# A change to a kernel

A Trainium2 kernel in raw Bass. Each change is traced through the code before it is run; then its result is given, and at the end why.

## The inputs

The reference program's inputs, by name, type and shape:

~~~text
L0_attn_hidden: float32 [16, 256, 128]
L0_attn_W_ctrl: float32 [128, 864]
L0_attn_b_ctrl: float32 [864]
L0_attn_W_block: float32 [64, 2, 2]
L0_attn_qconv_w: float32 [128, 4]
L0_attn_kconv_w: float32 [128, 4]
L0_attn_vconv_w: float32 [128, 4]
L0_attn_rms_m_w: float32 [8]
L0_attn_rms_v_w: float32 [128]
L0_attn_W_out: float32 [256, 128]
L0_attn_b_out: float32 [128]
L0_ffn_w_gate: float32 [352, 128]
L0_ffn_w_up: float32 [352, 128]
L0_ffn_w_down: float32 [128, 352]
~~~

## The kernel

This version passes the check below. Parts that the changes do not touch are left out, as marked.

~~~python
import concourse.bass as bass
from concourse import mybir
from contextlib import ExitStack
NB, NT, D = 16, 256, 128
NH, HD = 16, 8
F = 352
TAPS = 4
CT = 32
NC = NT // CT
NM = CT // 2
NTOK = NB * CT
NG = NTOK // 128
QB = 16
HH = 8
LO = D // HH
NZ = 6
# ... lines 17 to 19 left out
def build(nc, hidden, wcols, bcols, conv_rows, conv_cols, wblk, wffn_gate, wffn_up, wffn_down,
          wout, rmsm_col, rmsv_col, b_og, b_out, out, zscr, abscr, rscr):
# ... lines 22 to 24 left out
    with ExitStack() as ctx:
# ... lines 26 to 57 left out
        PQ = sb("PQ", [128, 2, NM, 128])
# ... lines 59 to 83 left out
        XNT = [sb(f"XNT{p}", [128, NB, CT]) for p in range(2)]
        Z = sb("Z", [128, NZ, NTOK])
# ... lines 86 to 90 left out
        LB = [sb(f"LB{p}", [128, LO, NZ, CT]) for p in range(2)]
        ABL = [sb(f"ABL{p}", [128, 4, CT]) for p in range(2)]
        SQ = sb("SQ", [128, LO, 2 * CT])
        ss, sr = sb("ss", [128, 2, 2 * CT]), sb("sr", [128, 2, 2 * CT])
        QK = [sb(f"QK{p}", [128, LO, 2, CT]) for p in range(2)]
        PR = sb("PR", [128, 2, LO, NM])
        CQ = sb("CQ", [128, 2, 2, NM])
        BC = [sb(f"BC{p}", [128, 2, 2, NM]) for p in range(2)]
        GA = [sb(f"GA{p}", [128, 2, NM]) for p in range(2)]
        A1B0 = sb("A1B0", [128, 2, NM])
        T1, T2 = sb("T1", [128, LO, NM]), sb("T2", [128, LO, NM])
        KH = [sb(f"KH{p}", [128, NM, 2, LO]) for p in range(2)]
        S = sb("S", [128, 2 * NM + 1, 2, HD, HD])
        MP = sb("MP", [128, 2, LO, HD])
        PD = sb("PD", [128, 2, 2, HD])
        DT = [sb(f"DT{p}", [128, NM, 2, LO]) for p in range(2)]
        OP = sb("OP", [128, 2, 128])
        OS = sb("OS", [128, 128])
        VP = sb("VP", [128, LO, 3])
        R = sb("R", [128, 2, NM, LO])
        TD = sb("TD", [128, NM, LO])
        RS = SQ[:, :, :].rearrange("q l t -> q (l t)")[:, 0:2 * NM * LO]
        rm, rq = sb("rm", [128, 64]), sb("rq", [128, 64])
        RO = [sb(f"RO{p}", [128, LO, CT]) for p in range(2)]
        VH = [sb(f"VH{p}", [128, HH, 3, CT]) for p in range(2)]
        PJ = [bank("PJ0"), bank("PJ1")]
        XT_B, GATE_B, UP_B, HT_B, M_B, V_B = (bank(n) for n in ("XT_B", "GATE_B", "UP_B", "HT_B", "M_B", "V_B"))
        R_B = XT_B
        VV = HT_B[:, 400:400 + NG]
        w_in, wf_in, cst, cv, cvd, cact, cact_d, wt_tr, wt_ev = (sem(n) for n in (
            "weights_loaded", "ffn_weights_loaded", "consts_set", "weights_ready", "weights_scaled", "weights_rounded", "setup_steps",
            "wt_transposed", "wt_copied"))
        x_in, xr_in, z_st, ro_st, oc_in, out_st = (sem(n) for n in (
            "x_loaded", "residual_loaded", "z_stored", "reads_stored", "outs_loaded", "out_stored"))
        lb_in = two("relaid_loaded")
        names = ("ln_stats ln_aggr ln_std ln_rstd xn_ready pj_done pj_evac f_evac n_ready f_ready sc_ready "
                 "rc_done sq_ready ss_ready st_ready ri_ready prepb cq_ready prod pred delta outer osum state gs "
                 "vprod vec reads rd_red rsq rms_sum rms_sd rms_inv vsq fin_m fin_v vsd vinv v2 sm outsum out_ready "
                 "qxd qxp xq_tr xqt gu sg hmul qhd qhp ht_tr ht dn gl gg og gt").split()
        s = {n: sem(n) for n in names}
        block = ctx.enter_context(nc.Block())
        def num(ch):
            return 2 * ch[0] + ch[1]
        def move(ch, d):
            return ch[0] + (ch[1] + d) // 2, (ch[1] + d) % 2
        def past(value):
            return not isinstance(value, int) or value > 0
# ... lines 138 to 144 stand in the diff
            for c in (0, 1):
                body((0, c), c)
            with eng.Fori(1, NC // 2 - 1) as i:
                body((i, 0), None)
                body((i, 1), None)
            for c in (NC - 2, NC - 1):
                body((c // 2, c % 2), c)
            after()
        def has(c, d):
            return c is None or 0 <= c + d < NC
        def bcast(ap, axis, n):
            shape = list(ap.shape)
            shape.insert(axis, n)
            return ap.unsqueeze(axis).broadcast_to(shape)
        hid_g = hidden.rearrange("(g l) t d -> l t g d", l=4)
        out_g = out.rearrange("(g l) t d -> l t g d", l=4)
        @block.sync
        def _(sp):
            def load_residual(ch):
                steps = steps_of(sp, ch)
                (n_out_ready,) = counts(sp, num(ch) + 1)
# ... lines 166 to 186 stand in the diff
                if past(n_vec):
# ... lines 188 to 195 stand in the diff
                (k, p), c = ch, num(ch)
                n_reads, n_vec, n_oc_in = counts(sp, 6 * c + 6, CT * c + CT, 32 * c)
                sp.wait_ge(s["reads"], n_reads)
                sp.wait_ge(s["vec"], n_vec)
                if past(n_oc_in):
                    sp.wait_ge(oc_in, n_oc_in)
                sp.dma_start(rscr[p, 0].rearrange("q l t -> q (l t)"), RO[p][:, :, :].rearrange("q l t -> q (l t)"))\
                    .then_inc(ro_st, 16)
                sp.dma_start(rscr[p, 1].rearrange("q (g e) t -> q g e t", e=2), VH[p][:, :, 0:2, :]).then_inc(ro_st, 16)
                n_ro_st, n_fin_v, n_vsq = counts(sp, 32 * c + 32, c, c)
                sp.wait_ge(ro_st, n_ro_st)
                if past(n_fin_v):
                    sp.wait_ge(s["fin_v"], n_fin_v)
                if past(n_vsq):
                    sp.wait_ge(s["vsq"], n_vsq)
                for n in range(2):
                    sp.dma_start(OC[:, n, :].rearrange("c (b t) -> c b t", t=CT),
                                 rscr[p, n].rearrange("(b h) l t -> (h l) b t", h=HH)).then_inc(oc_in, 16)
            def before():
                for dst, src in ((w_all[:, :], wcols), (b_all[:, :], bcols),
                                 (setup[:, 0:QKV * TAPS * 128], conv_rows.partition_broadcast(128)),
                                 (conv_col[:, :, :].rearrange("q n j -> q (n j)"), conv_cols),
                                 (blk[:, :, :].rearrange("q f e -> q (f e)"), wblk),
                                 (w_o[:, :, :], wout.rearrange("(n q) d -> q n d", q=128)),
                                 (rms_cols[:, 0:1], rmsm_col), (rms_cols[:, 1:2], rmsv_col),
                                 (bog_row[:, :], b_og), (bout_row[:, :], b_out)):
                    sp.dma_start(dst, src).then_inc(w_in, 16)
                sp.wait_ge(cst, 1)
                for n, w in enumerate((wffn_gate, wffn_up)):
                    for t in range(3):
                        r = min(128, F - 128 * t)
# ... lines 227 to 241 stand in the diff
                    store_z(move(ch, 2))
            def after():
                last = (NC // 2 - 1, 1)
                load_residual((NC // 2 - 1, 0))
                relay_reads(last)
                load_residual(last)
            run_chunks(sp, before, body, after)
        @block.gpsimd
        def _(pool):
            g = nc.gpsimd
            def quant_scaled(src, xh, rs, blocks, semaphore, value):
                return g.tensor_tensor(xh.rearrange("q (n b) -> q n b", b=QB), src.rearrange("q (n b) -> q n b", b=QB),
                                       bcast(rs, 2, QB), MUL).then_inc(semaphore, 1)
            def quant_round(xh, xm, sc, dsem, dval, psem, base, n):
                pool.wait_ge(dsem, dval)
                g.tensor_tensor(xh, xh, xm, ADD).then_inc(psem, 1)
                pool.wait_ge(psem, base + 2)
                g.tensor_tensor(xh, xh, xm, SUB).then_inc(psem, 1)
                pool.wait_ge(psem, base + 3)
            def x_scaled(ch):
                c, p = num(ch), ch[1]
                pool.wait_ge(s["qxd"], 6 * c + 4)
                if past(c):
                    pool.wait_ge(s["xq_tr"], c)
                quant_scaled(XN[p][:, :, :].rearrange("q g d -> q (g d)"), XH[:, :], xq_s[:, 3, :], 32, s["qxp"], 0)
            def x_round(ch):
                c = num(ch)
# ... lines 269 to 271 left out
            def h_scaled(ch):
                c = num(ch)
                pool.wait_ge(s["qhd"], 6 * c + 4)
                if past(NG * c):
                    pool.wait_ge(s["ht_tr"], NG * c)
                quant_scaled(HID[:, :], HH_[:, :], h_s[:, 3, :], 88, s["qhp"], 0)
# ... lines 278 to 292 left out
            def prepb_norm(ch):
# ... lines 294 to 296 left out
                if past(NM * (c - 1)):
                    pool.wait_ge(s["state"], NM * (c - 1))
                if past(6 * (c - 2) + 4):
                    pool.wait_ge(s["reads"], 6 * (c - 2) + 4)
                lb = LB[p][:, :, 0:2, :].rearrange("q (h i) n t -> q h i (n t)", i=HD)
# ... lines 302 to 309 left out
            def prepb_pair(ch):
# ... lines 311 to 322 left out
                v0, v1 = even(LB[p], 0, 2), odd(LB[p], 0, 2)
# ... lines 324 to 336 left out
            def state_slot(p, m):
                return 2 * NM if (p == 0 and m == 0) else NM * p + m
# ... lines 339 to 344 left out
            def reads_odd(ch):
                c, p = num(ch), ch[1]
                pool.wait_ge(s["state"], NM * c + NM)
                if past(2 * c):
                    pool.wait_ge(s["rd_red"], 2 * c)
                reads_times(ch, 1, 0, NM, NM * p + 1)
            def reads_even(ch):
                c, p = num(ch), ch[1]
                reads_times(ch, 0, 0, 1, state_slot(p, 0))
                reads_times(ch, 0, 1, NM, NM * p + 1)
                g.tensor_tensor(TD[:, :, :].rearrange("q m (h j) -> q m h j", j=HD),
                                DT[p][:, :, 0, :].rearrange("q m (h j) -> q m h j", j=HD),
                                bcast(BC[p][:, 1].rearrange("q h m -> q m h"), 3, HD), MUL).then_inc(s["reads"], 1)
            def reads_norm(ch):
                (k, p), c = ch, num(ch)
                pool.wait_ge(s["rms_inv"], c + 1)
                if past(32 * c):
                    pool.wait_ge(ro_st, 32 * c)
                for x in range(2):
                    g.tensor_tensor(RO[p][:, :, x:CT:2].rearrange("q (h j) m -> q m h j", j=HD),
                                    R[:, x].rearrange("q m (h j) -> q m h j", j=HD),
                                    bcast(rq[:, x * 32:x * 32 + 32].rearrange("q (m h) -> q m h", h=2), 3, HD),
                                    MUL).then_inc(s["reads"], 1)
            def angle_rest(ch):
                c = num(ch)
                pool.wait_ge(s["n_ready"], c + 1)
                if past(c):
                    pool.wait_ge(s["sc_ready"], c)
                g.tensor_tensor(YA[:, :], YA[:, :], YN[:, :], SUB).then_inc(s["f_ready"], 1)
# ... lines 374 to 381 stand in the diff
                pool.wait_ge(s["gl"], c + 1)
                pool.wait_ge(s["gt"], c + 1)
                if past(c):
                    pool.wait_ge(s["outsum"], c)
                g.tensor_tensor(GG[:, :], GL[:, :], GT[p][:, :], MUL).then_inc(s["gg"], 1)
            def finish(ch):
                (k, p), c = ch, num(ch)
                pool.wait_ge(s["sm"], c + 2)
                pool.wait_ge(s["gg"], c + 1)
                pool.wait_ge(xr_in, 64 * c + 64)
                g.tensor_tensor(SM[:, :], SM[:, :], GG[:, :], MUL).then_inc(s["outsum"], 1)
                pool.wait_ge(s["outsum"], c + 1)
                g.tensor_tensor(SM[:, :], SM[:, :], XR[:, :, :].rearrange("q g d -> q (g d)"), ADD)\
                    .then_inc(s["out_ready"], 1)
            def before():
                g.memset(wq_src[:, 0:768], 0.0).then_inc(cst, 1)
                g.memset(ident[:, :], 0.0).then_inc(cst, 1)
                g.memset(ones_row[:, :], 1.0).then_inc(cst, 1)
                g.memset(ones_col[:, :], 1.0).then_inc(cst, 1)
                g.memset(eps[:, 0:1], 1e-5).then_inc(cst, 1)
                g.memset(eps[:, 1:2], 1e-12).then_inc(cst, 1)
                g.memset(eps[:, 2:3], 1e-6).then_inc(cst, 1)
                g.memset(S[:, 2 * NM:2 * NM + 1], 0.0).then_inc(cst, 1)
                for p in range(2):
                    g.memset(VH[p][:, :, 2:3, :], 1.0).then_inc(cst, 1)
                g.memset(VH[1][:, :, 0:2, CT - 1:CT], 0.0).then_inc(cst, 1)
                for buffer, free in ((SM, out_st), (V2, s["sm"]), (XR[:, :, :].rearrange("q g d -> q (g d)"), s["out_ready"])):
# ... lines 409 to 414 left out
                                bcast(wq_s[:, 3, :], 2, QB), MUL).then_inc(cact, 1)
                pool.wait_ge(cvd, 6)
                g.tensor_tensor(wq_h[:, :], wq_h[:, :], wq_m[:, :], ADD).then_inc(cact, 1)
                pool.wait_ge(cact, 2)
                g.tensor_tensor(wq_h[:, :], wq_h[:, :], wq_m[:, :], SUB).then_inc(cact, 1)
                pool.wait_ge(cact, 3)
                g.tensor_tensor(wq_src[:, :].rearrange("q (n b) -> q n b", b=QB), wq_h[:, :].rearrange("q (n b) -> q n b", b=QB),
                                bcast(wq_s[:, 1, :], 2, QB), MUL).then_inc(cact, 1)
                angle_rest((0, 0))
                ret_cand((0, 0))
                prepb_norm((0, 0))
                prepb_pair((0, 0))
            def body(ch, c):
                nxt, nxt2, prv, prv2 = move(ch, 1), move(ch, 2), move(ch, -1), move(ch, -2)
                if c == 0:
                    angle_rest(nxt)
                x_scaled(ch)
                if has(c, -1):
                    reads_odd(prv)
                x_round(ch)
                if c == 0:
                    ret_cand(nxt)
                if has(c, -2):
                    finish(prv2)
                if has(c, -1):
                    reads_even(prv)
                if has(c, 2):
# ... lines 442 to 450 stand in the diff
                if has(c, 2):
                    ret_cand(nxt2)
                h_round(ch)
            def after():
                last = (NC // 2 - 1, 1)
                reads_odd(last)
                reads_even(last)
                finish((NC // 2 - 1, 0))
                reads_norm(last)
                gates(last)
                finish(last)
            run_chunks(pool, before, body, after)
        @block.scalar
        def _(act):
            a = nc.scalar
            def load_x(ch):
                steps = steps_of(act, ch)
                (n_xn_ready,) = counts(act, NG * num(ch))
                if past(n_xn_ready):
                    act.wait_ge(s["xn_ready"], n_xn_ready)
                for l in range(4):
                    act.dma_start(X[l * CT:(l + 1) * CT, :, :], hid_g[l, steps, :, :]).then_inc(x_in, 16)
            def ln_sqrt(ch):
                c, p = num(ch), ch[1]
                act.wait_ge(s["ln_aggr"], NG * c + NG)
                a.activation(ln_sd[p][:, :, 0], ln_mv[p][:, :, 1], ACT.Sqrt, bias=eps[:, 0:1]).then_inc(s["ln_std"], 1)
            def ln_normal(ch):
                (k, p), c = ch, num(ch)
                act.wait_ge(s["ln_rstd"], 2 * c + 2)
                if past(4 * (c - 2) + 1):
                    act.wait_ge(s["qxp"], 4 * (c - 2) + 1)
                if past(10 * (c - 2) + 1):
                    act.wait_ge(s["pj_done"], 10 * (c - 2) + 1)
                for t in range(NG):
                    a.activation(XN[p][:, t, :], X[:, t, :], ACT.Identity, bias=ln_sd[p][:, t, 2:3],
                                 scale=ln_sd[p][:, t, 1:2]).then_inc(s["xn_ready"], 1)
            def copy_xnt(ch):
                (k, p), c = ch, num(ch)
                if past(c - 1):
                    act.wait_ge(s["og"], c - 1)
                act.wait_ge(s["pj_done"], 10 * c + 1)
                a.activation(XNT[p][:, :, :], PJ[0][:, :].rearrange("q (b t) -> q b t", t=CT), ACT.Copy)\
                    .then_inc(s["pj_evac"], 1)
            def evac_qkv(ch, n, first=False):
# ... lines 495 to 501 stand in the diff
                if first:
                    t0 = TAPS - 1
                    for t in range(t0):
                        a.activation(dst[:, :, t], src[:, :, t], ACT.Silu, bias=conv_bias[:, n, TAPS - 1 - t:TAPS - t])
                a.activation(dst[:, :, t0:], src[:, :, t0:], ACT.Silu, bias=conv_bias[:, n, 0:1]).then_inc(s["pj_evac"], 1)
            def evac_cand(ch):
                c = num(ch)
                act.wait_ge(s["pj_done"], 10 * c + 3)
                if past(c):
                    act.wait_ge(s["rc_done"], c)
                a.activation(CAND[:, :], PJ[0][:, :], ACT.Silu, bias=b_all[:, 2:3]).then_inc(s["pj_evac"], 1)
            def evac_ang(ch):
                c = num(ch)
                act.wait_ge(s["pj_done"], 10 * c + 2)
                if past(c):
                    act.wait_ge(s["f_ready"], c)
                a.activation(YA[:, :], PJ[1][:, :], ACT.Identity, bias=ang_bias[:, :], scale=1.0 / TWO_PI)\
                    .then_inc(s["pj_evac"], 1)
            def sine(ch):
                c = num(ch)
                act.wait_ge(s["f_ready"], c + 1)
                if past(10 * c):
                    act.wait_ge(s["pj_done"], 10 * c)
                a.activation(YA[:, :], YA[:, :], ACT.Sin, scale=6.283185).then_inc(s["sc_ready"], 1)
            def evac_gates(ch):
                (k, p), c = ch, num(ch)
                act.wait_ge(s["pj_done"], 10 * c + 7)
                if past(2 * c):
                    act.wait_ge(s["f_evac"], 2 * c)
                if past(c):
                    act.wait_ge(s["rc_done"], c)
                a.activation(UPD[:, :], PJ[0][:, :], ACT.Sigmoid, bias=b_all[:, 0:1])
# ... lines 534 to 540 stand in the diff
                act.wait_ge(s["og"], c + 1)
                if past(c - 1):
                    act.wait_ge(s["gg"], c - 1)
# ... lines 544 to 550 stand in the diff
                    act.wait_ge(s["rms_sum"], c - 2)
                a.activation(SQ[:, :, :], LB[p][:, :, 0:2, :].rearrange("q l n t -> q l (n t)"), ACT.Square)\
                    .then_inc(s["sq_ready"], 1)
            def norms_sqrt(ch):
                c = num(ch)
                act.wait_ge(s["ss_ready"], c + 1)
                if past(14 * (c - 1) + 1):
                    act.wait_ge(s["prepb"], 14 * (c - 1) + 1)
                a.activation(sr[:, :, :], ss[:, :, :], ACT.Sqrt, bias=eps[:, 1:2]).then_inc(s["st_ready"], 1)
            def copy_xqt(ch):
                c = num(ch)
                act.wait_ge(s["xq_tr"], c + 1)
                if past(NG * c):
                    act.wait_ge(s["gu"], NG * c)
                a.activation(XQT[:, :], XT_B[:, :], ACT.Copy).then_inc(s["xqt"], 1)
            def silu_gate(ch, t):
                c = num(ch)
                act.wait_ge(s["gu"], NG * c + t + 1)
                if past(NG * c + t - 1):
                    act.wait_ge(s["hmul"], NG * c + t - 1)
                a.activation(SG[t % 2][:, :], GATE_B[:, 0:F], ACT.Silu).then_inc(s["sg"], 1)
            def copy_ht(ch, t):
                c = num(ch)
                act.wait_ge(s["ht_tr"], NG * c + t + 1)
                if past(NG * c + t - 1):
                    act.wait_ge(s["dn"], NG * c + t - 1)
                a.activation(HQT[t % 2][:, 0:2, :], HT_B[:, 0:256].rearrange("q (n d) -> q n d", d=128), ACT.Copy)
# ... lines 578 to 584 left out
            def reads_square(ch):
# ... lines 586 to 589 left out
                act.wait_ge(s["ss_ready"], min(c + 3, NC) if isinstance(c, int) else c + 3)
# ... lines 591 to 601 left out
            def vec_square(ch):
                (k, p), c = ch, num(ch)
                act.wait_ge(oc_in, 32 * c + 32)
                act.wait_ge(s["sm"], c + 1)
                a.activation(VSQ[:, :], OC[:, 1, :], ACT.Square, scale=D ** -0.5).then_inc(s["vsq"], 1)
            def vec_sqrt(ch):
                c = num(ch)
                act.wait_ge(s["fin_v"], c + 1)
                a.activation(v_s[:, 0, :], VV, ACT.Sqrt, bias=eps[:, 2:3]).then_inc(s["vsd"], 1)
            def vec_scale(ch):
                c = num(ch)
                act.wait_ge(s["vinv"], c + 1)
                act.wait_ge(s["sm"], c + 1)
                for t in range(NG):
                    ins = a.activation(V2[:, t * 128:(t + 1) * 128], V_B[:, t * 128:(t + 1) * 128], ACT.Copy,
                                       scale=v_s[:, 1, t:t + 1])
                ins.then_inc(s["v2"], 1)
            def store_out(ch):
                steps = steps_of(act, ch)
                (n_out_ready,) = counts(act, num(ch) + 2)
                act.wait_ge(s["out_ready"], n_out_ready)
                o = SM[:, :].rearrange("q (g d) -> q g d", g=NG)
                for l in range(4):
                    act.dma_start(out_g[l, steps, :, :], o[l * CT:(l + 1) * CT, :, :]).then_inc(out_st, 16)
            def before():
                load_x((0, 0))
                act.wait_ge(cst, 12)
                ln_sqrt((0, 0))
                ln_normal((0, 0))
# ... lines 631 to 636 stand in the diff
                evac_cand((0, 0))
                evac_qkv((0, 0), 0, first=True)
                evac_qkv((0, 0), 1, first=True)
                sine((0, 0))
                evac_qkv((0, 0), 2, first=True)
                evac_gates((0, 0))
                out_gate((0, 0))
                copy_xnt((0, 1))
                evac_ang((0, 1))
                evac_cand((0, 1))
                evac_qkv((0, 1), 0)
                squares((0, 0))
                norms_sqrt((0, 0))
                evac_qkv((0, 1), 1)
                evac_qkv((0, 1), 2)
                for n in range(2):
                    act.wait_ge(wt_tr, n + 1)
                    a.activation(w_gu[:, n, :], (GATE_B, UP_B)[n][:, 0:F], ACT.Copy).then_inc(wt_ev, 1)
                act.wait_ge(wt_tr, 3)
                a.activation(w_dn[:, 0:2, :], XT_B[:, 0:256].rearrange("q (n d) -> q n d", d=128), ACT.Copy)
                a.activation(w_dn[0:F - 256, 2, :], XT_B[0:F - 256, 256:384], ACT.Copy).then_inc(wt_ev, 1)
            def body(ch, c):
                nxt, nxt2, prv, prv2 = move(ch, 1), move(ch, 2), move(ch, -1), move(ch, -2)
# ... lines 660 to 667 stand in the diff
                    ln_sqrt(nxt2)
                    ln_normal(nxt2)
# ... lines 670 to 691 stand in the diff
                if has(c, -1):
                    copy_ht(prv, 1)
                if has(c, 2):
                    evac_qkv(nxt2, 2)
                silu_gate(ch, 3)
                if has(c, -1):
                    copy_ht(prv, 2)
                    copy_ht(prv, 3)
                    silu_down(prv)
                    reads_square(prv)
                if has(c, -2):
                    store_out(prv2)
                if has(c, 2):
                    sine(nxt2)
                if has(c, -1):
                    reads_sqrt(prv)
                if has(c, 2):
                    evac_gates(nxt2)
                if has(c, 1):
                    out_gate(nxt)
            def after():
                last, last2 = (NC // 2 - 1, 1), (NC // 2 - 1, 0)
                vec_square(last2)
                vec_sqrt(last2)
                vec_scale(last2)
                reads_square(last)
                reads_sqrt(last)
# ... lines 719 to 729 left out
        def _(dve):
# ... lines 731 to 781 left out
            def h_mul(ch, t):
                c = num(ch)
                dve.wait_ge(s["sg"], NG * c + t + 1)
                if past(4 * (c - 1) + 1):
                    dve.wait_ge(s["qhp"], 4 * (c - 1) + 1)
                v.tensor_tensor(HID[:, t * F:(t + 1) * F], SG[t % 2][:, :], UP_B[:, 0:F], MUL).then_inc(s["hmul"], 1)
            def sumsq(ch):
                c = num(ch)
                dve.wait_ge(s["sq_ready"], c + 1)
                if past(c):
                    dve.wait_ge(s["st_ready"], c)
                v.tensor_reduce(ss[:, :, :], SQ[:, :, :].rearrange("q (h i) t -> q h t i", i=HD), AX.X, ADD)\
                    .then_inc(s["ss_ready"], 1)
            def inv_norms(ch):
                c = num(ch)
                dve.wait_ge(s["st_ready"], c + 1)
                v.reciprocal(sr[:, :, :], sr[:, :, :]).then_inc(s["ri_ready"], 1)
            def pair_dots(ch):
                c = num(ch)
                dve.wait_ge(s["prepb"], 14 * c + 3)
                if past(14 * (c - 1) + 6):
                    dve.wait_ge(s["prepb"], 14 * (c - 1) + 6)
                v.tensor_reduce(CQ[:, :, :, :].rearrange("q x h m -> q (x h) m"),
                                PR[:, :, :, :].rearrange("q x (h i) m -> q (x h) m i", i=HD), AX.X, ADD)\
                    .then_inc(s["cq_ready"], 1)
            def angle_round(ch):
                c = num(ch)
                dve.wait_ge(s["pj_evac"], 8 * c + 2)
                if past(c):
                    dve.wait_ge(s["f_ready"], c)
                v.tensor_scalar(YN[:, :], YA[:, :], ROUND_INT, ROUND_INT, ADD, SUB).then_inc(s["n_ready"], 1)
            def rotations(ch):
# ... lines 814 to 820 stand in the diff
            def reads_meansq(ch):
                c = num(ch)
                dve.wait_ge(s["rsq"], c + 1)
                if past(c):
                    dve.wait_ge(s["rms_sd"], c)
                v.tensor_reduce(rm[:, :], RS[:, :].rearrange("q (n j) -> q n j", j=HD), AX.X, ADD)\
                    .then_inc(s["rms_sum"], 1)
            def reads_inv(ch):
                c = num(ch)
                dve.wait_ge(s["rms_sd"], c + 1)
                v.reciprocal(rq[:, :], rq[:, :]).then_inc(s["rms_inv"], 1)
            def vec_inv(ch):
                c = num(ch)
                dve.wait_ge(s["vsd"], c + 1)
                v.reciprocal(v_s[:, 1, :], v_s[:, 0, :]).then_inc(s["vinv"], 1)
            def final_sum(ch):
                c = num(ch)
                dve.wait_ge(s["v2"], c + 1)
                dve.wait_ge(s["fin_m"], c + 1)
                dve.wait_ge(out_st, 64 * c + 64)
                v.tensor_tensor(SM[:, :], M_B[:, :], V2[:, :], ADD).then_inc(s["sm"], 1)
            def vec_step(ch, t, part):
                (k, p), c = ch, num(ch)
                n = CT * c + t
                if part == 0:
                    if past(n):
                        dve.wait_ge(s["vec"], n)
                    prev = VH[1 - p][:, :, :, CT - 1] if t == 0 else VH[p][:, :, :, t - 1]
                    v.tensor_tensor(VP[:, :, :].rearrange("q (g e) f -> q g e f", e=2),
                                    LB[p][:, :, 3:6, t].rearrange("q (g e) f -> q g e f", e=2),
# ... lines 851 to 855 left out
            def pair_step(ch, m, fill):
                (k, p), c = ch, num(ch)
                n = NM * c + m
                qk, lb = QK[p], LB[p]
                slot = 2 * NM if (p == 0 and m == 0) else NM * p + m
# ... lines 861 to 886 left out
                if m == NM - 1:
                    if past(7 * (c - 1) + 3):
                        dve.wait_ge(s["reads"], 6 * (c - 1) + 3)
                for hl in range(2):
                    ins = v.scalar_tensor_tensor(S[:, NM * p + m + 1, hl].rearrange("q i j -> q (i j)"),
# ... lines 892 to 923 left out
                ln_aggregate((0, 1))
                ln_inverse((0, 1))
                dve.wait_ge(wf_in, 112)
                quant_scale(wq_src[:, :], wq_s, cvd, 0)
                dve.wait_ge(cact, 1)
                quant_magic(wq_h[:, :], wq_m[:, :], cvd, 0)
                angle_round((0, 0))
                rotations((0, 0))
                sumsq((0, 0))
                inv_norms((0, 0))
                pair_dots((0, 0))
            def body(ch, c):
                (k, p) = ch
                nxt, nxt2, prv, prv2 = move(ch, 1), move(ch, 2), move(ch, -1), move(ch, -2)
                def fill(m):
                    if c == 0:
                        if m == 0:
                            angle_round(nxt)
                        if m == 3:
                            rotations(nxt)
                    if m == 0 and has(c, 2):
                        ln_stats(nxt2)
                        dve.wait_ge(s["ln_stats"], NG * num(nxt2) + NG)
                    if m == 0:
                        x_scale(ch)
                    if has(c, 2):
                        if m == 0:
# ... lines 951 to 977 stand in the diff
                            reads_meansq(prv)
                        if m == 13:
                            reads_inv(prv)
                    if m == 12:
                        h_magic(ch)
                dve.wait_ge(s["prepb"], 14 * num(ch) + 14)
                if past(32 * (num(ch) - 1)):
                    dve.wait_ge(ro_st, 32 * (num(ch) - 1))
                for m in range(NM):
                    pair_step(ch, m, fill)
            def after():
                last, last2 = (NC // 2 - 1, 1), (NC // 2 - 1, 0)
                vec_inv(last2)
                final_sum(last2)
                reads_meansq(last)
                reads_inv(last)
                vec_inv(last)
                final_sum(last)
            run_chunks(dve, before, body, after)
        @block.tensor
        def _(pe):
            mm, tr = nc.tensor.matmul, nc.tensor.transpose
            def turn(c, u):
                if u < 2:
                    if past(2 * c - 1 + u):
                        pe.wait_ge(s["f_evac"], 2 * c - 1 + u)
                else:
                    if past(8 * c + u - 1):
                        pe.wait_ge(s["pj_evac"], 8 * c + u - 1)
# ... lines 1007 to 1014 left out
            def project(ch, u, col, first=False):
                c, p = num(ch), ch[1]
                turn(c, u)
                if u == 1:
                    pe.wait_ge(s["pj_evac"], 8 * c + 1)
# ... lines 1020 to 1047 left out
            def reads_sum(ch, x):
                c = num(ch)
                if isinstance(c, int):
# ... lines 1051 to 1104 left out
            def final(ch):
                (k, p), c = ch, num(ch)
                pe.wait_ge(oc_in, 32 * c + 32)
                pe.wait_ge(s["gt"], min(c + 3, NC) if isinstance(c, int) else c + 3)
# ... lines 1109 to 1143 left out
            def body(ch, c):
                nxt, nxt2, prv, prv2 = move(ch, 1), move(ch, 2), move(ch, -1), move(ch, -2)
                if c == 0:
                    project(nxt, 6, W_UG)
                    project(nxt, 7, W_AB)
                    rotate(nxt)
# ... lines 1150 to 1152 left out
                if has(c, 2):
                    transpose_xn(nxt2)
                transpose_xq(ch)
                if has(c, 2):
                    project(nxt2, *TURNS[0])
                    project(nxt2, *TURNS[1])
                gate_up(ch, 0)
                for t in range(1, NG):
                    if has(c, 2):
                        project(nxt2, *TURNS[1 + t])
# ... lines 1163 to 1170 left out
                if has(c, 2):
                    project(nxt2, *TURNS[5])
                    project(nxt2, *TURNS[6])
                    rotate(nxt2)
                if has(c, 1):
                    out_gate(nxt)
# ... lines 1177 to 1185 left out
def kernel(**inputs):
# ... lines 1187 to 1191 left out
    W, b = np.asarray(inputs[pre + "W_ctrl"]), np.asarray(inputs[pre + "b_ctrl"])
    off = np.cumsum([0, D, D // 2, D, D, D, D, NH, NH, D])
    ug, ang, cand, q, k, v, al, be, og = (slice(off[i], off[i + 1]) for i in range(9))
    ab = np.array([(off[6] + 2 * hh + hl, off[7] + 2 * hh + hl)[n] for hh in range(HH) for n in range(2) for hl in range(2)])
    cols = [W[:, ug], W[:, ang], W[:, ang], W[:, cand], W[:, q], W[:, k], W[:, v], W[:, ab], W[:, og]]
    bab = np.concatenate([b[ab], np.zeros(96, b.dtype)])
    bcol = np.stack([b[ug], np.concatenate([b[ang], b[ang]]), b[cand], b[q], b[k], b[v], bab], axis=1)
    conv = np.stack([np.asarray(inputs[pre + n]) for n in ("qconv_w", "kconv_w", "vconv_w")])
    wb = np.asarray(inputs[pre + "W_block"])
    arrays = {
        "hidden": x,
        "wcols": np.ascontiguousarray(np.concatenate(cols, axis=1)),
        "bcols": np.ascontiguousarray(bcol),
        "conv_rows": np.ascontiguousarray(conv.transpose(0, 2, 1).reshape(-1)),
        "conv_cols": np.ascontiguousarray(conv.transpose(1, 0, 2).reshape(D, -1)),
        "wblk": np.ascontiguousarray(np.concatenate([wb, wb[:, :, ::-1]]).reshape(128, 4)),
        "w_gate": np.ascontiguousarray(inputs["L0_ffn_w_gate"]),
        "w_up": np.ascontiguousarray(inputs["L0_ffn_w_up"]),
        "w_down": np.ascontiguousarray(inputs["L0_ffn_w_down"]),
        "w_out": np.ascontiguousarray(inputs[pre + "W_out"]),
        "rms_m": np.ascontiguousarray(np.tile(np.asarray(inputs[pre + "rms_m_w"]), NH).reshape(D, 1)),
        "rms_v": np.ascontiguousarray(np.asarray(inputs[pre + "rms_v_w"]).reshape(D, 1)),
        "b_og": np.ascontiguousarray(b[og].reshape(1, D)),
        "b_out": np.ascontiguousarray(np.asarray(inputs[pre + "b_out"]).reshape(1, D)),
    }
    nc = bacc.Bacc("TRN2", target_bir_lowering=False, num_devices=1)
# ... lines 1218 to 1224 stand in the diff
    r = run(nc, [{n + "_in": a for n, a in arrays.items()}], core_ids=[0])
    return r.results[0]["out_dram"]
~~~

## The check

Each version is built for the chip and then run in the instruction-level simulator with its race detector on. The run must end, and the outputs must be finite and agree with the reference within bounds. A version can fail by a data race, a semaphore race, a deadlock, NaN or inf, wrong values, a read of memory that it has not written, or a refusal by the build. The simulator fills memory that was never written with NaN and refuses most reads of bytes that still belong to an earlier tile.

## Change 1, to the kernel above

~~~diff
--- before.py
+++ after.py
@@ -138,7 +138,7 @@
         def counts(eng, *values):
             return [x if isinstance(x, int) else eng.snap(eng.to_reg(x)) for x in values]
         def steps_of(eng, ch):
-            start = num(ch) * CT
+            start = num(ch) * CT if isinstance(ch[0], int) else (num(ch) * CT) % NT
             return bass.ds(start if isinstance(start, int) else eng.snap(eng.to_reg(start), min_val=0, max_val=NT - CT), CT)
         def run_chunks(eng, before, body, after):
             before()
@@ -166,21 +166,29 @@
                 sp.wait_ge(s["out_ready"], n_out_ready)
                 for l in range(4):
                     sp.dma_start(XR[l * CT:(l + 1) * CT, :, :], hid_g[l, steps, :, :]).then_inc(xr_in, 16)
+            def store_qkv(ch):
+                (k, p), c = ch, num(ch)
+                n_pj_evac, n_lb_in = counts(sp, 8 * c + 6, 48 * k)
+                sp.wait_ge(s["pj_evac"], n_pj_evac)
+                if past(n_lb_in):
+                    sp.wait_ge(lb_in[p], n_lb_in)
+                sp.dma_start(zscr[p, 0].rearrange("b c n t -> c n b t"),
+                             Z[:, 0:3, :].rearrange("c n (b t) -> c n b t", t=CT)).then_inc(z_st, 16)
             def store_z(ch):
                 (k, p), c = ch, num(ch)
-                n_pj_evac, n_f_evac, n_rc_done, n_lb_in = counts(sp, 8 * c + 8, 2 * c + 2, c + 1, 32 * k)
+                n_pj_evac, n_f_evac, n_rc_done, n_lb_in = counts(sp, 8 * c + 8, 2 * c + 2, c + 1, 48 * k)
                 sp.wait_ge(s["pj_evac"], n_pj_evac)
                 sp.wait_ge(s["f_evac"], n_f_evac)
                 sp.wait_ge(s["rc_done"], n_rc_done)
                 if past(n_lb_in):
                     sp.wait_ge(lb_in[p], n_lb_in)
-                sp.dma_start(zscr[p].rearrange("b c n t -> c n b t"),
-                             Z[:, :, :].rearrange("c n (b t) -> c n b t", t=CT)).then_inc(z_st, 16)
+                sp.dma_start(zscr[p, 1].rearrange("b c n t -> c n b t"),
+                             Z[:, 3:, :].rearrange("c n (b t) -> c n b t", t=CT)).then_inc(z_st, 16)
                 sp.dma_start(abscr[p].rearrange("b c t -> c b t"), AB[:, :].rearrange("c (b t) -> c b t", t=CT))\
                     .then_inc(z_st, 16)
             def load_relaid(ch):
                 (k, p), c = ch, num(ch)
-                n_z_st, n_state, n_vec, n_prepb = counts(sp, 32 * c + 32, NM * (c - 1), CT * (c - 1), 14 * (c - 1))
+                n_z_st, n_state, n_vec, n_prepb = counts(sp, 48 * c + 48, NM * (c - 1), CT * (c - 1), 14 * (c - 1))
                 sp.wait_ge(z_st, n_z_st)
                 if past(n_state):
                     sp.wait_ge(s["state"], n_state)
@@ -188,8 +196,9 @@
                     sp.wait_ge(s["vec"], n_vec)
                 if past(n_prepb):
                     sp.wait_ge(s["prepb"], n_prepb)
-                sp.dma_start(LB[p][:, :, :, :].rearrange("q l n t -> q (l n t)"),
-                             zscr[p].rearrange("b (h l) n t -> (b h) (l n t)", l=LO)).then_inc(lb_in[p], 16)
+                for n in range(2):
+                    sp.dma_start(LB[p][:, :, 3 * n:3 * n + 3, :].rearrange("q l n t -> q l (n t)"),
+                                 zscr[p, n].rearrange("b (h l) n t -> (b h) l (n t)", l=LO)).then_inc(lb_in[p], 16)
                 sp.dma_start(ABL[p][:, :, :].rearrange("q a t -> q (a t)"),
                              abscr[p].rearrange("b (h a) t -> (b h) (a t)", a=4)).then_inc(lb_in[p], 16)
             def relay_reads(ch):
@@ -227,15 +236,19 @@
                         sp.dma_start(wq_src[0:r, (3 * n + t) * 128:(3 * n + t + 1) * 128], w[128 * t:128 * t + r, :])\
                             .then_inc(wf_in, 16)
                 sp.dma_start(wq_src[:, 768:NWQ], wffn_down).then_inc(wf_in, 16)
+                store_qkv((0, 0))
                 store_z((0, 0))
                 load_relaid((0, 0))
             def body(ch, c):
                 if c == 0:
+                    store_qkv((0, 1))
                     store_z((0, 1))
                 if has(c, 1):
                     load_relaid(move(ch, 1))
                 if has(c, -2):
                     load_residual(move(ch, -2))
+                if has(c, 2):
+                    store_qkv(move(ch, 2))
                 if has(c, -1):
                     relay_reads(move(ch, -1))
                 if has(c, 2):
@@ -374,8 +387,8 @@
             def ret_cand(ch):
                 (k, p), c = ch, num(ch)
                 pool.wait_ge(s["pj_evac"], 8 * c + 7)
-                if past(32 * c):
-                    pool.wait_ge(z_st, 32 * c)
+                if past(48 * c):
+                    pool.wait_ge(z_st, 48 * c)
                 g.tensor_tensor(Z[:, 5, :], RET[:, :], CAND[:, :], MUL).then_inc(s["rc_done"], 1)
             def gates(ch):
                 (k, p), c = ch, num(ch)
@@ -442,9 +455,9 @@
                     angle_rest(nxt2)
                 if has(c, 1):
                     prepb_norm(nxt)
-                h_scaled(ch)
                 if has(c, 1):
                     prepb_pair(nxt)
+                h_scaled(ch)
                 if has(c, -1):
                     gates(prv)
                     reads_norm(prv)
@@ -495,7 +508,7 @@
                 (k, p), c = ch, num(ch)
                 act.wait_ge(s["pj_done"], 10 * c + 4 + n)
                 if past(32 * c):
-                    act.wait_ge(z_st, 32 * c)
+                    act.wait_ge(z_st, 48 * c)
                 src = PJ[(1 + n) % 2][:, :].rearrange("q (b t) -> q b t", t=CT)
                 dst = Z[:, n, :].rearrange("q (b t) -> q b t", t=CT)
                 t0 = 0
@@ -534,7 +547,7 @@
                 a.activation(RET[:, :], PJ[0][:, :], ACT.Sigmoid, bias=neg_bug[:, :], scale=-1.0).then_inc(s["pj_evac"], 1)
                 act.wait_ge(s["pj_done"], 10 * c + 8)
                 if past(32 * c):
-                    act.wait_ge(z_st, 32 * c)
+                    act.wait_ge(z_st, 48 * c)
                 a.activation(AB[:, :], PJ[1][0:32, :], ACT.Sigmoid, bias=b_all[0:32, 6:7]).then_inc(s["pj_evac"], 1)
             def out_gate(ch):
                 (k, p), c = ch, num(ch)
@@ -544,7 +557,7 @@
                 a.activation(GT[p][:, :], M_B[:, :], ACT.Sigmoid).then_inc(s["gt"], 1)
             def squares(ch):
                 (k, p), c = ch, num(ch)
-                act.wait_ge(lb_in[p], 32 * k + 32)
+                act.wait_ge(lb_in[p], 48 * k + 48)
                 if past(c):
                     act.wait_ge(s["ss_ready"], c)
                 if past(c - 2):
@@ -631,6 +644,7 @@
                 load_x((0, 1))
                 ln_sqrt((0, 1))
                 ln_normal((0, 1))
+                load_x((1, 0))
                 act.wait_ge(cv, 1)
                 copy_xnt((0, 0))
                 evac_ang((0, 0))
@@ -660,8 +674,6 @@
                 if c == 0:
                     sine(nxt)
                     evac_gates(nxt)
-                if has(c, 2):
-                    load_x(nxt2)
                 if has(c, -2):
                     vec_square(prv2)
                 if has(c, 2):
@@ -670,22 +682,24 @@
                 if has(c, -2):
                     vec_sqrt(prv2)
                     vec_scale(prv2)
+                if has(c, 1):
+                    squares(nxt)
                 if has(c, 2):
                     copy_xnt(nxt2)
                 copy_xqt(ch)
                 if has(c, 2):
                     evac_ang(nxt2)
                     evac_cand(nxt2)
+                if has(c, 3):
+                    load_x(move(ch, 3))
+                if has(c, 1):
+                    norms_sqrt(nxt)
                 silu_gate(ch, 0)
-                if has(c, 1):
-                    squares(nxt)
                 if has(c, 2):
                     evac_qkv(nxt2, 0)
                 silu_gate(ch, 1)
                 if has(c, -1):
                     copy_ht(prv, 0)
-                if has(c, 1):
-                    norms_sqrt(nxt)
                 if has(c, 2):
                     evac_qkv(nxt2, 1)
                 silu_gate(ch, 2)
@@ -814,7 +828,7 @@
                 (k, p), c = ch, num(ch)
                 dve.wait_ge(s["pj_evac"], 8 * c + 7)
                 if past(32 * c):
-                    dve.wait_ge(z_st, 32 * c)
+                    dve.wait_ge(z_st, 48 * c)
                 for f in range(2):
                     dve.wait_ge(s["pj_done"], 10 * c + 9 + f)
                     v.tensor_tensor(Z[:, 3 + f, :], PJ[f][:, :], UPD[:, :], MUL).then_inc(s["f_evac"], 1)
@@ -951,27 +965,27 @@
                             ln_aggregate(nxt2)
                         if m == 1:
                             ln_inverse(nxt2)
-                        if m == 5:
+                        if m == 4:
                             angle_round(nxt2)
                         if m == 14:
                             rotations(nxt2)
-                    if m == 2:
+                    if m == 1:
                         x_magic(ch)
                     if has(c, -2):
                         if m == 2:
                             vec_inv(prv2)
                         if m == 3:
                             final_sum(prv2)
-                    if 5 <= m < 5 + NG:
-                        h_mul(ch, m - 5)
+                    if 6 <= m < 6 + NG:
+                        h_mul(ch, m - 6)
                     if has(c, 1):
-                        if m == 6:
+                        if m == (5 if c == 0 else 3):
                             sumsq(nxt)
-                        if m == 8:
+                        if m == (7 if c == 0 else 5):
                             inv_norms(nxt)
-                    if m == 9:
+                    if m == 10:
                         h_scale(ch)
-                    if m == 10 and has(c, 1):
+                    if m == (10 if c == 0 else 8) and has(c, 1):
                         pair_dots(nxt)
                     if has(c, -1):
                         if m == 11:
@@ -1218,7 +1232,7 @@
     f = mybir.dt.float32
     args = [nc.dram_tensor(n + "_in", a.shape, f, kind="ExternalInput").ap() for n, a in arrays.items()]
     o = nc.dram_tensor("out_dram", (NB, NT, D), f, kind="ExternalOutput").ap()
-    zscr = nc.dram_tensor("z_scratch", (2, NB, D, NZ, CT), f).ap()
+    zscr = nc.dram_tensor("z_scratch", (2, 2, NB, D, NZ // 2, CT), f).ap()
     abscr = nc.dram_tensor("ab_scratch", (2, NB, 32, CT), f).ap()
     rscr = nc.dram_tensor("reads_scratch", (2, 2, 128, LO, CT), f).ap()
     build(nc, *args, o, zscr, abscr, rscr)
~~~

### Trace

1. Hunks in order.
- `steps_of`: the register start becomes `(num(ch) * CT) % NT`.
- SP: new `store_qkv` (Z[0:3] to `zscr[p, 0]`, 16 on `z_st`). `store_z` moves Z[3:] to `zscr[p, 1]`. Per chunk `z_st` goes from 32 to 48 and `lb_in[p]` from 32 to 48. `load_relaid` uses two LB loads plus ABL.
- SP body: `store_qkv` is called before `relay_reads`.
- Pool: `ret_cand` waits 48c; `prepb_pair` precedes `h_scaled`.
- ACT: `z_st` and `lb_in` counts; `load_x` runs three chunks ahead; `squares` and `norms_sqrt` move earlier.
- DVE: the `z_st` count, and slots for `angle_round`, `x_magic`, `h_mul`, `sumsq`, `inv_norms`, `h_scale`, `pair_dots`.
- `z_scratch` gets shape (2, 2, NB, D, 3, CT).

2. Shapes. `zscr[p, 0]` is (16, 128, 3, 32). The store view is c n b t = 128, 3, 16, 32, as is `Z[:, 0:3, :]` split by t=32. The load view `(b h) l (n t)` has h step 8·96 = 768 and b step 128·96 = 12288 = 16·768, so b and h merge into 128 rows. LB's side is q, l (step 192), and 96 contiguous elements. Both are 128 × 8 × 96. The partition is dim 0 on both SBUF sides. A store makes 128·3·16 = 6144 runs over 16 engines, far below 65,535 each. LB slots 0..2 receive q, k, v and 3..5 receive the rotated pair and the candidate, as `squares` (0:2) and `vec_step` (3:6) expect.

3. `z_st` totals: one 16 from `store_qkv`, two from `store_z`, 48 a chunk. `load_relaid(c)` waits 48c+48. For c=0, SP's `before` issues both stores, then waits 48. Body 0 issues chunk 1's stores, waits 96, then runs `store_qkv` of chunk 2. In body 3 (middle), `load_relaid(4)` waits 240 before `store_qkv(5)` is issued. Can a later store's early engine increments fill an earlier count, the hazard the Trainium skill describes in its DMA page for transfers sharing a semaphore? Chunk c's first store is issued only after SP has seen the full 48c, so values above 48c belong to chunk c alone. Both stores of one chunk are awaited only as a full total.

4. Z reuse. `evac_qkv(c)`, `rotations(c)` and `ret_cand(c)` wait for 48c, all stores of chunk c-1. `store_qkv(c)` may be in flight while slots 3..5 are written, but it reads 0..2 only. It waits `pj_evac` 8c+6: copy_xnt 1, ang 2, cand 3, q 4, k 5, v 6. That matches. The unchanged guard `if past(32 * c)` is false only for c=0, the same as 48c.

5. `lb_in[p]`: three increments of 16 give 48 a load. `squares` waits 48k+48. `store_qkv` and `store_z` of chunk 2k+p wait 48k, so the earlier parity-p load has finished reading `zscr[p]`. No other wait on `lb_in` is printed; the left-out lines cannot be judged.

6. `load_x` three ahead. `before` loads 0, 1, 2. Body 0 loads 3, body 1 loads 4, and the register loop (chunks 2..5) loads 5, 6, 7 and 8. Static bodies 6 and 7 fail `has(c, 3)`. Is chunk 8 out of bounds? The start is 256 % 256 = 0, within [0, 224], so it reads valid rows. Its wait is `xn_ready` 32, and `ln_normal(7)` ran earlier in body 5, making 4·8 = 32. X has no later reader. No access conflicts with that final load. Whether `%` lowers on a register expression is not shown.

7. X overwrites for real chunks: in body c, `load_x(c+3)` waits `xn_ready` 4(c+3), reached by `ln_normal(c+2)` above it. That one waited `ln_rstd`, after DVE's statistics. So only one load is in flight on `x_in`.

8. Could ACT's early `squares(nxt)` close a cycle? Body 0: `squares((0,1))` needs `lb_in[1]` 48, hence `f_evac` 4 (rotations at m=3), `rc_done` 2 and `pj_evac` 16. ACT ran `sine(nxt)` and `evac_gates(nxt)` first. DVE up to m=3 needs `ln_std` (before `squares`) and `qxp` 1 from Pool's `x_scaled`, fed by `x_scale` at m=0. Pool's `angle_rest(nxt)` is fed by `angle_round(nxt)` at m=0. All of this lies ahead of `squares`. At m=4 `angle_round(nxt2)` needs `evac_ang(2)`, after `squares`; the rotations at m=3 are already done. `sumsq` at m=5 then releases `norms_sqrt`, which releases `silu_gate(0)` for `h_mul` at m=6. The special case for c=0 is therefore consistent.

9. Middle body, c=3: `load_relaid(4)` needs stores of chunk 4 issued in body 2, dependent on rotations(4) at m=14 of body 2 and its `evac_gates`. Neither needs ACT's body 3. DVE's `final_sum(1)` at m=3 needs `vec_scale(1)`, before `squares`. `sumsq(4)` at m=3 needs `squares(4)`; `norms_sqrt(4)` follows `evac_ang(5)`, which does not need m=4. `inv_norms` at m=5 feeds Pool, and `pair_dots` at m=8 needs `prepb` 14·4+3 from Pool, not behind `h_scaled`. `h_scale` at m=10 follows `h_mul` at 6..9, and `h_magic` at m=12 gets `h_scaled` after `prepb_pair`, whose dots came at m=8. In body 0 they come at m=10, still before 12. No cycle appears.

10. SQ shares bytes with RS. `squares(c+1)` waits `ss_ready` c+1 and `rms_sum` c-1, which is `reads_meansq(c-2)` in body c-1. `reads_square(c-1)` comes later on ACT and waits `ss_ready` c+2, which is `sumsq(c+1)`. At the tail, min(9, 8) = 8 is reached. Both directions are ordered.

11. `sr` and `ss`: `norms_sqrt(c+1)` waits `prepb` 14c+1 and `ss_ready` c+2; `sumsq` waits the previous `st_ready`. LB[1-p] is rewritten only after `state` NM·c, `vec` CT·c and `prepb` 14c. Moving `prepb_pair` ahead of `h_scaled` drops the incidental wait on `qhd`. `prepb_norm` printed above it still holds `state` NM·c for the parity buffers, and CQ is guarded by `prepb` 14(c-1)+6 in `pair_dots`. The waits inside `prepb_pair` are left out.

12. SP order: `store_qkv(c+2)` now precedes `relay_reads(c-1)`. It needs `evac_qkv(nxt2, 2)`, behind copies of `prv` hidden tiles and `silu_gate(2)`. Those need h_mul and body c-1's `h_round`, not the relay of c-1. The DVE body-start wait is `ro_st` 32(c-1), relays up to c-2, issued in body c-1. `load_residual` stays ahead, so Pool's `finish(prv2)` is not starved.

13. Weighing: counts, layouts and the new order agree in every printed place. The riskiest access is the eighth-chunk prefetch into X, closed by `% NT` and the `xn_ready` 32 wait; next is `squares` writing SQ, closed by its `rms_sum` wait. Residual doubt sits in left-out waits and the modulo expression. The forecast is a pass.

Verdict before the run: it passes the check (chance of passing: 82 in 100).

### Result

The version passed the check.

## Why change 1 passed

A near version deadlocked:

~~~text
DeadlockException: Deadlock detected!
simulate(): machine quiescent with 42 timeline(s) still parked — deadlock:
  core 0 I-1119: parked on SemWait { wait: SyncWait { sync_type: semaphore, id: 130, ant_name: Some("ss_ready"), wait_mode: sem_ge_imm, wait_value: Some(2), wait_reg: None }, receive_overhead_ns: 4 }
  core 0 I-2187: parked on SemWait { wait: SyncWait { sync_type: semaphore, id: 164, ant_name: Some("sg"), wait_mode: sem_ge_imm, wait_value: Some(1), wait_reg: None }, receive_overhead_ns: 7 }
[cut]
~~~

From that version to this one:

~~~diff
--- before.py
+++ after.py
@@ -980,7 +980,7 @@
                         h_mul(ch, m - 6)
                     if has(c, 1):
-                        if m == (6 if c == 0 else 3):
+                        if m == (5 if c == 0 else 3):
                             sumsq(nxt)
-                        if m == (8 if c == 0 else 5):
+                        if m == (7 if c == 0 else 5):
                             inv_norms(nxt)
                     if m == 10:
~~~

The place where this could most easily have broken is body 0. On the scalar engine `norms_sqrt(nxt)` now stands before `silu_gate(ch, 0)`. It waits for `ss_ready` 2 (`c + 1` with c = 1), which only `sumsq((0, 1))` supplies. On the vector engine `h_mul(ch, 0)` runs in slot m = 6 (`6 <= m < 6 + NG`) and waits for `sg` 1, from `silu_gate(ch, 0)`. So `sumsq` must precede the first `h_mul`.

`if m == (5 if c == 0 else 3):` ensures it. It also stays after `rotations(nxt)` at m = 3, whose `f_evac` 4 the relayed load behind `squares(nxt)` needs.

In the near version `sumsq` stood at m = 6, and within `fill` the `h_mul` lines come before it. `h_mul` waited for `silu_gate`, which sat behind `norms_sqrt`, which waited for `sumsq`, which sat behind `h_mul`. The message matches: I-1119 parked on `ss_ready` with value 2, I-2187 on `sg` with value 1. It names no engines, so scalar for the first and vector for the second is likely.

The rule comes from the code's waits together with in-order engine queues; the Trainium skill's PSUM page calls the ScalarE and VectorE queues strict FIFO. The `inv_norms` move from 8 to 7 has no separate run. The simulator pass settles nothing about the chip.

The trace in hindsight. The forecast was right. Step 8 decided it: "`sumsq` at m=5 then releases `norms_sqrt`, which releases `silu_gate(0)` for `h_mul` at m=6". This is the cycle the near version fell into, with the counts `ss_ready` 2 and `sg` 1.

Step 2 is false in its numbers, though its conclusion of 128 merged rows holds. `LO = D // HH` is 16, not 8, so the h step is 16·96 = 1536, the b step 12288 is 8·1536, and both sides of a load are 128 × 16 × 96. With the step's l of 8, b and h would merge into 256 rows.

Recounted: 240 for `load_relaid(4)`, 59 as `prepb` for `pair_dots` of chunk 4, and start 256 % 256 = 0 for the surplus load.

The pass settles two doubts of steps 6 and 11 for this checker: the `%` on a register value builds and runs, and the left-out waits inside `prepb_pair` let the new order finish. Steps 5, 11 and 13 left part of their case to left-out lines.

To carry over. When a wait is moved earlier on one in-order engine, check that its producer on the other engine stands before every instruction there that waits for something now behind the moved wait, including the order of the `if` blocks within one slot and the special case of the first trip.
